# A change to a kernel

A Trainium2 kernel in Tile for eight cores. Each change is traced through the code before it is run; then its result is given, and at the end why.

## The inputs

From the reference program:

~~~python
kernel_name = 'mk_hybrid_d1_jaxref_r8_379b2b'
~~~

The reference program's inputs, by name, type and shape, before any split over the cores:

~~~text
L0_attn_a_x: bfloat16 [4, 512, 128]
L0_attn_a_Wq: bfloat16 [128, 128]
L0_attn_a_Wk: bfloat16 [128, 128]
L0_attn_a_Wv: bfloat16 [128, 128]
L0_attn_a_Wo: bfloat16 [128, 128]
L0_attn_a_bo: bfloat16 [128]
L0_attn_b_A: bfloat16 [256, 16]
L0_attn_b_Bm: bfloat16 [256, 16]
L0_attn_b_Cm: bfloat16 [16, 256]
L0_attn_b_Dv: bfloat16 [256]
L0_attn_b_W_dt: bfloat16 [256, 1]
L0_attn_b_conv_w: bfloat16 [256, 1, 3]
L0_attn_b_W_in: bfloat16 [512, 128]
L0_attn_b_W_out: bfloat16 [128, 256]
L0_ffn_Wg: bfloat16 [8, 128]
L0_ffn_bg: bfloat16 [8]
L0_ffn_bias: bfloat16 [8]
L0_ffn_W1: bfloat16 [8, 512, 128]
L0_ffn_b1: bfloat16 [8, 512]
L0_ffn_W2: bfloat16 [8, 128, 512]
L0_ffn_b2: bfloat16 [8, 128]
L0_ffn_Ws1: bfloat16 [512, 128]
L0_ffn_bs1: bfloat16 [512]
L0_ffn_Ws2: bfloat16 [128, 512]
L0_ffn_bs2: bfloat16 [128]
~~~

## The kernel

This version passes the check below.

~~~python
import ml_dtypes
import numpy as np
from concourse import bass, mybir
from concourse.kernels.custom_comms.operand import DstId, remote_transfer
from concourse.libnrt import (
    PhysicalAddress,
    get_dma_mask_from_physical,
    logical_to_physical_core_id,
)
BF = mybir.dt.bfloat16
F32 = mybir.dt.float32
AF = mybir.ActivationFunctionType
OP = mybir.AluOpType
AX = mybir.AxisListType
EPS = 1e-5
THR = 1.0
K_ID, K_NEG, K_HM, K_DM, K_N = 0, 128, 256, 272, 288
C_I0, C_I1, C_COS1, C_SIN1, C_N1 = 0, 128, 256, 768, 1280
D_COS2, D_SIN2, D_SOB, D_SPA, D_SOA, D_SPB, D_SIG, D_N2 = 0, 384, 768, 770, 772, 774, 776, 784
SLOTS = ((3, 1), (0, 1), (2, 0), (3, 2), (1, 0))
def input_shard_spec():
    return {"L0_attn_a_x": (("core_a", "core_b"), None, None)}
def build_consts():
    k = np.zeros((128, K_N), np.float32)
    k[:, K_ID : K_ID + 128] = np.eye(128)
    k[:, K_NEG : K_NEG + 128] = np.tril(np.full((128, 128), -80000.0), -1)
    for h in range(16):
        k[h * 8 : h * 8 + 8, K_HM + h] = 1
        for o in (0, 8):
            k[(64 if h < 8 else 0) + h % 8 + o, K_DM + h] = 1
    c1 = np.zeros((2, 128, C_N1), np.float32)
    c2 = np.zeros((2, 128, D_N2), np.float32)
    inv = 1.0 / 10000.0 ** (np.arange(0, 8, 2, dtype=np.float32) / 8)
    for s in range(2):
        c1[s, :, C_I0 : C_I0 + 128] = np.eye(128) * (1 - s)
        c1[s, :, C_I1 : C_I1 + 128] = np.eye(128) * s
        def table(fn, slots):
            pos = np.concatenate([SLOTS[i][s] * 128 + np.arange(128, dtype=np.float32) for i in slots])
            return fn(pos[None, :] * inv[(np.arange(128) % 8) // 2][:, None])
        c1[s, :, C_COS1 : C_COS1 + 512] = table(np.cos, (0, 1, 1, 2))
        c1[s, :, C_SIN1 : C_SIN1 + 512] = table(np.sin, (0, 1, 1, 2))
        c2[s, :, D_COS2 : D_COS2 + 384] = table(np.cos, (3, 3, 4))
        c2[s, :, D_SIN2 : D_SIN2 + 384] = table(np.sin, (3, 3, 4))
        if s == 0:
            c2[s, 0, D_SPA + 1] = 1
            c2[s, 1, D_SPB + 0] = 1
        else:
            c2[s, 1, D_SPA + 0] = 1
            c2[s, 0, D_SPB + 1] = 1
            c2[s, 0, D_SOB + 1] = 1
            c2[s, 127, D_SOA + 0] = 1
        c2[s, :, D_SIG] = s
        c2[s, :, D_SIG + 1] = 1 - s
    cv = lambda a: a.astype(ml_dtypes.bfloat16)
    return cv(k), cv(c1.reshape(256, C_N1)), cv(c2.reshape(256, D_N2))
def send_arms(tc):
    for arm in tc.SwitchCoreId([mybir.EngineType.Pool], n=512):
        rank = arm.logical % 8
        base = arm.logical - rank
        def to(r, base=base, arm=arm):
            dst = logical_to_physical_core_id(base + r, arm.node_id_4, trn_type="TRN2")
            pa = PhysicalAddress.from_phys(dst)
            src = logical_to_physical_core_id(arm.logical, arm.node_id_4, trn_type="TRN2")
            mask = get_dma_mask_from_physical(src, dst)
            return DstId(rid=pa.rid, pnc=pa.pnc), [1 << b for b in range(16) if mask >> b & 1]
        yield rank, to
def kernel(tc, ins, outs):
    nc = tc.nc
    x = ins["L0_attn_a_x"]
    out = outs[0]
    P = lambda n: ins["L0_attn_a_" + n]
    S = lambda n: ins["L0_attn_b_" + n]
    Fi = lambda n: ins["L0_ffn_" + n]
    k0, k1, k2 = build_consts()
    kc0 = nc.inline_tensor(k0, "kc0")
    kc1 = nc.inline_tensor(k1, "kc1")
    kc2 = nc.inline_tensor(k2, "kc2")
    ydr = nc.dram_tensor("ydr", [4, 512, 128], BF)
    V, A, G, T, SP = nc.vector, nc.scalar, nc.gpsimd, nc.tensor, nc.sync
    with (
        tc.manual_schedule(),
        tc.sbuf_pool(name="w", bufs=1) as wp,
        tc.sbuf_pool(name="t", bufs=2) as tp,
        tc.sbuf_pool(name="h", bufs=5) as hp,
        tc.sbuf_pool(name="p", bufs=4) as pp_,
        tc.psum_pool(name="big", bufs=2) as pbig,
        tc.psum_pool(name="sa0", bufs=1) as psa0,
        tc.psum_pool(name="sa1", bufs=1) as psa1,
        tc.psum_pool(name="sb0", bufs=1) as psb0,
        tc.psum_pool(name="sb1", bufs=1) as psb1,
    ):
        cnt = [0]
        def big():
            cnt[0] += 1
            return pbig.tile([128, 1024], F32, name=f"big{cnt[0]}", tag="big")
        turn, held = [0, 0], [False]
        def sm(j, dt=F32):
            cnt[0] += 1
            skip(j)
            k = 1 if held[0] and j == 0 else turn[j]
            return ((psa0, psa1), (psb0, psb1))[j][k].tile(
                [128, 512 if dt == F32 else 1024], dt, name=f"s{cnt[0]}", tag=f"s{j}{k}"
            )
        def skip(j):
            turn[j] = 1 - turn[j]
        def W(shape, dt, name):
            return wp.tile(shape, dt, name=name)
        def mm(o, l, r, st=True, sp=True):
            return T.matmul(o, lhsT=l, rhs=r, start=st, stop=sp, skip_group_check=True)
        xb = W([128, 4, 128], BF, "xb")
        kc = W([128, K_N], BF, "kc")
        c1 = W([128, C_N1], BF, "c1")
        c2 = W([128, D_N2], BF, "c2")
        wT = W([128, 4, 128], BF, "wT")
        W1T = W([128, 9, 512], BF, "W1T")
        W2T = W([128, 4, 9, 128], BF, "W2T")
        WinT = W([128, 512], BF, "WinT")
        w0 = W([128, 9, 512], BF, "w0")
        WoutT = W([128, 2, 128], BF, "WoutT")
        CmT = W([128, 2, 16], BF, "CmT")
        SP.dma_start(out=xb[:], in_=x[0].rearrange("(b p) d -> p b d", p=128))
        for i, n in enumerate(("Wq", "Wk", "Wv")):
            SP.dma_start_transpose(out=wT[:, i : i + 1, :], in_=P(n)[:, :])
        SP.dma_start_transpose(out=W1T[:, 8:9, :], in_=Fi("Ws1")[:, :])
        SP.dma_start_transpose(
            out=W1T[:, 0:8, :].rearrange("p e h -> p (e h)").unsqueeze(1),
            in_=Fi("W1")[:, :, :].rearrange("e h d -> (e h) d"),
        )
        SP.dma_start_transpose(out=wT[:, 3:4, :], in_=P("Wo")[:, :])
        SP.dma_start_transpose(out=W2T[:, :, 8, :], in_=Fi("Ws2")[:, :])
        for a in range(3):
            SP.dma_start(
                out=w0[:, 3 * a : 3 * a + 3, :].rearrange("p e h -> p (e h)"),
                in_=W1T[0:1, 3 * a : 3 * a + 3, :].rearrange("p e h -> p (e h)").unsqueeze(1).to_broadcast([1, 128, 1536]),
            )
        SP.dma_start_transpose(out=WinT[:].unsqueeze(1), in_=S("W_in")[:, :])
        SP.dma_start_transpose(out=WoutT[:], in_=S("W_out")[:, :])
        SP.dma_start_transpose(out=CmT[:], in_=S("Cm")[:, :])
        for e in (0, 4):
            SP.dma_start_transpose(
                out=W2T[:, :, e : e + 4, :].rearrange("p a e d -> p a (e d)"),
                in_=Fi("W2")[e : e + 4, :, :].rearrange("e d h -> (e d) h"),
            )
        s_ = A.partition_id() & 1
        A.dma_start(out=c1[:], in_=kc1[bass.ds(s_ * 128, 128), :])
        A.preload_act_table(AF.Exp)
        A.dma_start(out=c2[:], in_=kc2[bass.ds(s_ * 128, 128), :])
        G.dma_start(out=kc[:], in_=kc0[:, :])
        boB = W([128, 128], BF, "boB")
        G.dma_start(out=boB[:], in_=P("bo")[:].partition_broadcast(128))
        Wgn = W([8, 128], BF, "Wgn")
        G.dma_start(out=Wgn[:], in_=Fi("Wg")[:, :])
        gb = W([8, 2], BF, "gb")
        G.dma_start(out=gb[:, 0:1], in_=Fi("bg")[:].unsqueeze(1))
        G.dma_start(out=gb[:, 1:2], in_=Fi("bias")[:].unsqueeze(1))
        mhalf = W([128, 4], F32, "mhalf")
        V.memset(mhalf[:], -0.5)
        wz = W([128, 512], BF, "wz")
        V.memset(wz[:], 0.0)
        warm = sm(1)
        def keep_warm(n, to=None):
            for _ in range(n):
                mm((to or warm)[:, 0:512], wz[:, 0:128], wz[:])
        keep_warm(9)
        b2z = W([128, 128], BF, "b2z")
        V.memset(b2z[:], 0.0)
        CmZ = W([96, 2, 256], BF, "CmZ")
        V.memset(CmZ[:], 0.0)
        Va = W([128, 5, 16, 9], BF, "Va")
        V.memset(Va[:, 0:3, :, 8:9], 1.0)
        QA = W([128, 16, 256], BF, "QA")
        QB = W([128, 16, 128], BF, "QB")
        KL = W([128, 256], BF, "KL")
        KH = W([128, 2, 256], BF, "KH")
        V.memset(QA[64:128, 0:8, :], 0.0)
        V.memset(QB[64:128, 0:8, :], 0.0)
        G.memset(KL[64:128, :], 0.0)
        G.memset(KH[0:64, 1, :], 0.0)
        A.copy(out=QA[0:64, 8:16, :], in_=wz[0:64, 0:256].unsqueeze(1).to_broadcast([64, 8, 256]))
        gram = sm(1)
        for i in range(2):
            mm(gram[:, i * 128 : (i + 1) * 128], wT[:, i, :], wT[:, i, :])
        gsq = W([128, 256], BF, "gsq")
        A.activation(out=gsq[:], in_=gram[:, 0:256], func=AF.Square)
        A.copy(out=QB[0:64, 8:16, :], in_=wz[0:64, 0:128].unsqueeze(1).to_broadcast([64, 8, 128]))
        ST = {}
        def stats_tile(e, tag, nb):
            st = ST[tag] = W([128, nb, 9], F32, f"st{tag}")
            e.memset(st[:], 0.0)
            e.memset(st[:, :, 8:9], 128 * EPS)
        for tag in ("a0", "a1"):
            stats_tile(V, tag, 2)
        def stats(src, nb, tag, between=None):
            st = ST[tag]
            mv = tp.tile([128, nb, 2], F32, name=f"mv{tag}", tag=f"mv{nb}")
            rs = tp.tile([128, nb], F32, name=f"rs{tag}", tag=f"rs{nb}")
            for j in range(nb):
                V.bn_stats(out=st[:, j, 0:6], in_=src[:, j, :])
            if between:
                between()
            for j in range(nb):
                V.bn_aggr(out=mv[:, j, :], in_=st[:, j, :])
            G.tensor_tensor(out=rs[:], in0=mv[:, :, 1], in1=mhalf[:, 0:nb], op=OP.pow)
            return mv, rs
        def normed(dst, src, mv, rs, j):
            return V.tensor_scalar(
                out=dst, in0=src, scalar1=mv[:, j, 0:1], scalar2=rs[:, j : j + 1], op0=OP.subtract, op1=OP.mult
            )
        ident = kc[:, K_ID : K_ID + 128]
        lo = stats(xb[:, 0:2, :], 2, "a0")
        hi = stats(xb[:, 2:4, :], 2, "a1")
        HM = W([128, 16, 128], BF, "HM")
        G.tensor_copy(out=HM[:], in_=kc[:, K_HM : K_HM + 16].unsqueeze(2).to_broadcast([128, 16, 128]))
        AB = W([128, 2, 2, 16], BF, "AB")
        G.dma_start(out=AB[:, 0], in_=S("A")[:, :].rearrange("(a p) n -> p a n", p=128))
        G.dma_start(out=AB[:, 1], in_=S("Bm")[:, :].rearrange("(a p) n -> p a n", p=128))
        Wdt = W([128, 2, 2], BF, "Wdt")
        G.dma_start(out=Wdt[:, 0, :], in_=S("W_dt")[:, :].rearrange("(a p) o -> p (a o)", p=128))
        xh = W([128, 4, 128], BF, "xh")
        def norm_in(*blocks):
            for b in blocks:
                normed(xh[:, b, :], xb[:, b, :], *(lo, hi)[b // 2], b % 2)
        norm_in(0, 1)
        wR = W([128, 2, 64, 2], BF, "wR")
        wv = wT[:, 0:2, :].rearrange("p w (i two) -> p w i two", two=2)
        V.tensor_scalar(out=wR[:, :, :, 0], in0=wv[:, :, :, 1], scalar1=-1.0, scalar2=None, op0=OP.mult)
        V.tensor_copy(out=wR[:, :, :, 1], in_=wv[:, :, :, 0])
        norm_in(3, 2)
        wq, wk = wT[:, 0, :], wT[:, 1, :]
        wqr, wkr = (wR[:, i].rearrange("p i t -> p (i t)") for i in range(2))
        sg = W([128, 2], F32, "sg")
        V.tensor_copy(out=sg[:], in_=c2[:, D_SIG : D_SIG + 2])
        for i in range(2):
            V.tensor_copy(out=Va[:, 3 + i, :, 8:9], in_=sg[:, i : i + 1].unsqueeze(1).to_broadcast([128, 16, 1]))
        Fq = sm(1)
        for i in range(2):
            mm(Fq[:, i * 16 : (i + 1) * 16], gsq[:, i * 128 : (i + 1) * 128], kc[:, K_HM : K_HM + 16], i == 0, True)
        ones = W([128, 1], BF, "ones")
        V.memset(ones[:], 1.0)
        Fm = W([128, 2, 16], BF, "Fm")
        Fs = W([1, 32], F32, "Fs")
        ok = W([1, 16], F32, "ok")
        safe = W([1, 1], mybir.dt.int32, "safe")
        xs1 = big()
        xs2 = sm(0)
        for i in (1, 0, 2, 3, 4):
            o = xs1[:, i * 128 : (i + 1) * 128] if i < 3 else xs2[:, (i - 3) * 128 : (i - 2) * 128]
            b0, b1 = SLOTS[i]
            mm(o, xh[:, b0, :], c1[:, C_I0 : C_I0 + 128], True, False)
            mm(o, xh[:, b1, :], c1[:, C_I1 : C_I1 + 128], False, True)
        V.tensor_tensor(
            out=Fm[:], in0=Fq[:, 0:32].rearrange("p (i h) -> p i h", i=2),
            in1=kc[:, K_HM : K_HM + 16].unsqueeze(1).to_broadcast([128, 2, 16]), op=OP.mult,
        )
        Ft = sm(1)
        mm(Ft[0:1, 0:32], ones[:], Fm[:].rearrange("p i h -> p (i h)"))
        xT1 = W([128, 384], BF, "xT1")
        xT2 = W([128, 256], BF, "xT2")
        A.copy(out=xT1[:], in_=xs1[:, 0:384])
        V.tensor_copy(out=xT2[:], in_=xs2[:, 0:256])
        V.tensor_copy(out=Fs[:], in_=Ft[0:1, 0:32])
        V.scalar_tensor_tensor(
            out=ok[:], in0=Fs[:, 0:16], scalar=(16.0 / 70.0) ** 4, in1=Fs[:, 16:32], op0=OP.mult, op1=OP.mult
        )
        V.tensor_scalar(out=ok[:], in0=ok[:], scalar1=THR, scalar2=None, op0=OP.is_le)
        V.tensor_reduce(out=safe[:], in_=ok[:], axis=AX.X, op=OP.min)
        qk1 = W([128, 512], BF, "qk1")
        q2 = W([128, 128], BF, "q2")
        pr1, pm1, pq2 = sm(1), big(), big()
        for pp, a, b in ((pr1, wqr, wkr), (pm1, wq, wk)):
            mm(pp[:, 0:256], a, xT1[:, 0:256])
            mm(pp[:, 256:512], b, xT1[:, 128:384])
        for o, a, b in ((0, wqr, wkr), (512, wq, wk)):
            mm(pq2[:, o : o + 128], a, xT2[:, 0:128])
            mm(pq2[:, o + 128 : o + 384], b, xT2[:, 0:256])
        vp = sm(0)
        for i, xv in enumerate((xT1[:, 128:256], xT1[:, 256:384], xT2[:, 0:128], xT2[:, 128:256])):
            mm(vp[:, i * 128 : (i + 1) * 128], xv, wT[:, 2, :])
        vh = lambda i: vp[:, i * 128 : (i + 1) * 128].rearrange("p (h d) -> p h d", h=16)
        r1 = [W([128, 512], BF, f"r1{i}") for i in range(3)]
        r2 = [W([128, 384], BF, f"r2{i}") for i in range(4)]
        A.copy(out=r1[0][:], in_=pr1[:])
        V.tensor_tensor(out=r1[1][:], in0=pm1[:, 0:512], in1=c1[:, C_COS1 : C_COS1 + 512], op=OP.mult)
        safe_r = nc.values_load(
            safe[0:1, 0:1], engines=[mybir.EngineType.PE, mybir.EngineType.DVE],
            skip_runtime_bounds_check_because="only compared with zero",
        )
        V.tensor_tensor(out=r1[2][:], in0=r1[0][:], in1=c1[:, C_SIN1 : C_SIN1 + 512], op=OP.mult)
        V.tensor_tensor(out=qk1[:], in0=r1[1][:], in1=r1[2][:], op=OP.add)
        A.copy(out=r2[0][:], in_=pq2[:, 0:384])
        A.copy(out=r2[1][:], in_=pq2[:, 512:896])
        G.tensor_copy(out=KH[:, 0, :], in_=qk1[:, 256:512])
        G.dma_start(out=Wdt[:, 1, :], in_=S("Dv")[:].rearrange("(a p) -> p a", p=128))
        cwB = W([128, 256, 3], BF, "cwB")
        G.dma_start(
            out=cwB[:].rearrange("p e k -> p (e k)"),
            in_=S("conv_w")[:, :, :].rearrange("e o k -> (e o k)").partition_broadcast(128),
        )
        DvB = W([128, 256], BF, "DvB")
        G.dma_start(out=DvB[:], in_=S("Dv")[:].partition_broadcast(128))
        Winn = W([128, 2, 128], BF, "Winn")
        G.dma_start(out=Winn[:], in_=S("W_in")[256:512, :].rearrange("(a p) d -> p a d", p=128))
        def rope2():
            V.tensor_tensor(out=r2[2][:], in0=r2[0][:], in1=c2[:, D_SIN2 : D_SIN2 + 384], op=OP.mult)
            V.tensor_tensor(out=r2[3][:], in0=r2[1][:], in1=c2[:, D_COS2 : D_COS2 + 384], op=OP.mult)
            V.tensor_tensor(out=q2[:], in0=r2[2][:, 0:128], in1=r2[3][:, 0:128], op=OP.add)
            V.tensor_tensor(out=KL[0:64, :], in0=r2[2][0:64, 128:384], in1=r2[3][0:64, 128:384], op=OP.add)
            yield
            V.tensor_tensor(out=KH[64:128, 1, :], in0=r2[2][64:128, 128:384], in1=r2[3][64:128, 128:384], op=OP.add)
        def half(h0):
            return slice(0, 64) if h0 < 8 else slice(64, 128)
        def maskA(h0, n):
            r = half(h0)
            V.tensor_tensor(
                out=QA[r, h0 : h0 + n, :].rearrange("p h (b c) -> p h b c", b=2),
                in0=qk1[r, 0:256].rearrange("p (b c) -> p b c", b=2).unsqueeze(1).to_broadcast([64, n, 2, 128]),
                in1=HM[r, h0 : h0 + n, :].unsqueeze(2).to_broadcast([64, n, 2, 128]),
                op=OP.mult,
            )
        def maskB(h0, n):
            r = half(h0)
            V.tensor_tensor(
                out=QB[r, h0 : h0 + n, :], in0=q2[r, :].unsqueeze(1).to_broadcast([64, n, 128]),
                in1=HM[r, h0 : h0 + n, :], op=OP.mult,
            )
        keys = [
            [c[:, i * 128 : (i + 1) * 128] for c in cs for i in range(2)]
            for cs in ((qk1[:, 256:512], KL[:]), (KH[:, 0, :], KH[:, 1, :]))
        ]
        K_A, K_O2, K_B, K_O1 = range(4)
        neg = kc[:, K_NEG : K_NEG + 128]
        def softexp(sp, name):
            pT = pp_.tile([128, 8, 128], BF, name=name, tag="pT")
            n = 8 // len(sp)
            for i, t in enumerate(sp):
                A.activation(
                    out=pT[:, i * n : (i + 1) * n, :].rearrange("p u c -> p (u c)"), in_=t[:], func=AF.Exp, scale=0.125
                )
            return pT
        def score_tiles(i):
            return [sm(1), sm(1)] if i % 3 == 2 else [big()]
        def unit(sp, u):
            n = 8 // len(sp)
            return sp[u // n][:, u % n * 128 : (u % n + 1) * 128]
        def scoresA(g):
            sp = score_tiles(g)
            for i in range(4):
                h = 4 * g + i
                kk = keys[h // 8]
                mm(unit(sp, 2 * i), kk[K_A], QA[:, h, 128:256], True, False)
                mm(unit(sp, 2 * i), ident, neg, False, True)
                mm(unit(sp, 2 * i + 1), kk[K_O2], QA[:, h, 0:128])
            return sp
        def valuesA(g, pT):
            for i in range(4):
                h = 4 * g + i
                mm(oA[:, :, h, :], pT[:, 2 * i + 1, :], Va[:, 3:5, h, :], g == 0 and i == 0, False)
                mm(oA[:, 0, h, :], pT[:, 2 * i, :], Va[:, 0, h, :], False, True)
        keysB = (K_A, K_B, K_O1)
        def scoresB(g):
            sp = score_tiles(4 + g)
            for i in range(8):
                h, k = divmod(8 * g + i, 3)
                mm(unit(sp, i), keys[h // 8][keysB[k]], QB[:, h, :], True, k != 1)
                if k == 1:
                    mm(unit(sp, i), ident, neg, False, True)
            return sp
        def valuesB(g, pT):
            for i in range(8):
                h, k = divmod(8 * g + i, 3)
                mm(oB[:, h, :], pT[:, i, :], Va[:, k, h, :], False, k == 2)
        x1 = W([128, 2, 128], F32, "x1")
        obs = W([128, 16, 9], F32, "obs")
        WgT = W([128, 8], BF, "WgT")
        Wg2 = W([8, 128], BF, "Wg2")
        gc = W([8, 1], F32, "gc")
        def gate_weights():
            V.tensor_copy(out=gc[:], in_=Wgn[:, 0:1])
            V.tensor_scalar(out=Wg2[:], in0=Wgn[:], scalar1=gc[:], scalar2=None, op0=OP.subtract)
            V.tensor_tensor(out=Wg2[:, 0:1], in0=gb[:, 0:1], in1=gb[:, 1:2], op=OP.add)
        def gate_weights_T():
            pt = sm(0, BF)
            T.transpose(out=pt[:, 0:8], in_=Wg2[:], identity=ident[0:8, 0:8])
            V.tensor_copy(out=WgT[:], in_=pt[:, 0:8])
        A.copy(out=Va[:, 0, :, 0:8], in_=vh(0))
        for i in range(2):
            A.activation(out=Va[:, 3 + i, :, 0:8], in_=vh(1), func=AF.Copy, scale=sg[:, i : i + 1])
        A.copy(out=Va[:, 1:3, :, 0:8], in_=vp[:, 256:512].rearrange("p (b h d) -> p b h d", b=2, h=16))
        def true_max():
            MA = W([128, 256], BF, "MA")
            MB = W([128, 512], BF, "MB")
            for h in range(0, 16, 4):
                maskA(h, 4)
            for _ in rope2():
                pass
            maskB(0, 8)
            maskB(8, 8)
            pt = sm(1, BF)
            T.transpose(out=pt[:, 0:128], in_=neg, identity=ident)
            V.memset(MB[:], 0.0)
            V.tensor_copy(out=MA[:, 0:128], in_=pt[:, 0:128])
            V.tensor_copy(out=MB[:, 256:384], in_=pt[:, 0:128])
            for o, c in ((MA, 1), (MB, 0)):
                V.tensor_scalar(
                    out=o[:, 128:256], in0=sg[:, c : c + 1].to_broadcast([128, 128]), scalar1=-80000.0, scalar2=None,
                    op0=OP.mult,
                )
            bt = big()
            mx = W([128, 3, 16], F32, "mx")
            for g in range(4):
                for i in range(4):
                    o = bt[:, i * 256 : (i + 1) * 256]
                    mm(o, QA[:, 4 * g + i, 128:256], qk1[:, 256:512], True, False)
                    mm(o, ident, MA[:], False, True)
                    V.tensor_reduce(out=mx[:, 0, 4 * g + i : 4 * g + i + 1], in_=o, axis=AX.X, op=OP.max)
            for g in range(8):
                for i in range(2):
                    o = bt[:, i * 512 : (i + 1) * 512]
                    q = QB[:, 2 * g + i, :]
                    mm(o[:, 0:256], q, qk1[:, 256:512], True, False)
                    mm(o[:, 256:512], q, KL[:] if g < 4 else KH[:, 1, :], False, False)
                    mm(o, ident, MB[:], False, True)
                    V.tensor_reduce(out=mx[:, 1, 2 * g + i : 2 * g + i + 1], in_=o, axis=AX.X, op=OP.max)
            V.tensor_scalar(out=mx[:, 2, :], in0=mx[:, 0, :], scalar1=sg[:, 0:1], scalar2=None, op0=OP.mult)
            V.scalar_tensor_tensor(
                out=mx[:, 2, :], in0=mx[:, 1, :], scalar=sg[:, 1:2], in1=mx[:, 2, :], op0=OP.mult, op1=OP.add
            )
            MT = W([128, 3, 128], BF, "MT")
            V.memset(MT[:], 0.0)
            for c, h in ((64, 0), (0, 8)):
                V.tensor_scalar(out=MT[:, :, c : c + 8], in0=mx[:, :, h : h + 8], scalar1=-1.0, scalar2=None, op0=OP.mult)
                V.scalar_tensor_tensor(
                    out=MT[:, :, c + 8 : c + 16], in0=mx[:, :, h : h + 8], scalar=-1.0, in1=MT[:, :, c : c + 8],
                    op0=OP.mult, op1=OP.subtract,
                )
            pt = sm(1, BF)
            for i in range(3):
                T.transpose(out=pt[:, i * 128 : (i + 1) * 128], in_=MT[:, i, :], identity=ident)
            for r, h in ((slice(64, 80), slice(0, 8)), (slice(0, 16), slice(8, 16))):
                for i, o in enumerate((QA[:, :, 128:256], QB[:, :, :], QA[:, :, 0:128])):
                    V.tensor_tensor(
                        out=o[r, h, :], in0=pt[r, i * 128 : (i + 1) * 128].unsqueeze(1).to_broadcast([16, 8, 128]),
                        in1=kc[r, K_DM + h.start : K_DM + h.stop].unsqueeze(2).to_broadcast([16, 8, 128]), op=OP.mult,
                    )
            V.memset(qk1[64:80, 256:512], 1.0)
            V.memset(KL[64:80, :], 1.0)
            V.memset(KH[0:16, :, :], 1.0)
        with tc.If(safe_r == 0):
            true_max()
        maskA(0, 2)
        maskA(2, 2)
        sps = [scoresA(0)]
        maskA(4, 4)
        maskA(8, 4)
        maskA(12, 4)
        rope_b = rope2()
        next(rope_b)
        maskB(0, 8)
        next(rope_b, None)
        maskB(8, 8)
        skip(0)
        held[0] = True
        ov = psa0.tile([128, 512], F32, name="ov", tag="s00")
        oA = ov[:, 0:288].rearrange("p (b h d) -> p b h d", b=2, h=16)
        oB = ov[:, 288:432].rearrange("p (h d) -> p h d", h=16)
        W1p = W([128, 9, 512], BF, "W1p")
        units = [(e, t) for e in range(9) for t in range(4)]
        groups = [units[i : i + 8] for i in range(0, 36, 8)]
        xt = [[W([128, 128], BF, f"xt{f}{j}") for j in range(2)] for f in range(2)]
        wr = [[W([128, 128], BF, f"wr{f}{j}") for j in range(2)] for f in range(2)]
        def frames():
            tags = ("f00", "f01", "s0", "s1", "f10", "f11")
            st = W([128, 6, 9], F32, "stn")
            G.memset(st[:], 0.0)
            G.memset(st[:, :, 8:9], 128 * EPS)
            for i, tag in enumerate(tags):
                ST[tag] = st[:, i : i + 1, :]
            for f in range(2):
                for j in range(2):
                    G.memset(xt[f][j][:, 0:1], 1.0)
                    G.memset(wr[f][j][:], 0.0)
                    G.memset(wr[f][j][:, 8:9], 1.0)
        def post_attn(j):
            rec = tp.tile([128, 16, 1], F32, name=f"rec{j}", tag="rec")
            at = tp.tile([128, 128], BF, name=f"at{j}", tag="at")
            if j == 0:
                o = oA[:, 0]
            else:
                tot = W([128, 16, 9], F32, "tot")
                V.tensor_tensor(out=tot[:], in0=oB, in1=obs[:], op=OP.add)
                o = tot[:]
            V.reciprocal(out=rec[:], in_=o[:, :, 8:9])
            V.tensor_tensor(
                out=at[:].rearrange("p (h d) -> p h d", h=16), in0=o[:, :, 0:8], in1=rec[:].to_broadcast([128, 16, 8]),
                op=OP.mult,
            )
            if j == 0:
                V.tensor_copy(out=obs[:], in_=oA[:, 1])
            yield
            pt = sm(j, BF)
            T.transpose(out=pt[:, 0:128], in_=at[:], identity=ident)
            atT = tp.tile([128, 128], BF, name=f"atT{j}", tag="atT")
            V.tensor_copy(out=atT[:], in_=pt[:, 0:128])
            yield
            po = sm(j)
            b0, b1 = SLOTS[3 if j else 1]
            mm(po[:, 0:128], c1[:, C_I0 : C_I0 + 128], xb[:, b0, :], True, False)
            mm(po[:, 0:128], c1[:, C_I1 : C_I1 + 128], xb[:, b1, :], False, False)
            mm(po[:, 0:128], atT[:], wT[:, 3, :], False, True)
            V.tensor_tensor(out=x1[:, j, :], in0=po[:, 0:128], in1=boB[:], op=OP.add)
        class FFN:
            def __init__(self, f, j, xin, xout):
                self.f, self.j, self.xin, self.xout = f, j, xin, xout
                self.tag = f"{f}{j}"
                self.hs, self.hb, self.po = {}, {}, {}
                self.side = []
            def norm(self):
                f, j = self.f, self.j
                mv, rs = stats(self.xin[:, j : j + 1, :], 1, "f" + self.tag)
                yield
                normed(xt[f][j][:, 1:128], self.xin[:, j, 1:128], mv, rs, 0)
                yield
                pt = sm(j, BF)
                T.transpose(out=pt[:, 0:128], in_=xt[f][j][:], identity=ident)
                self.xT = W([128, 128], BF, f"xT{self.tag}")
                V.tensor_copy(out=self.xT[:], in_=pt[:, 0:128])
            def logits(self):
                j = self.j
                lg = sm(j)
                mm(lg[:, 0:8], self.xT[:], WgT[:])
                self.ls = tp.tile([128, 8], F32, name=f"ls{self.tag}", tag="ls")
                self.m8 = tp.tile([128, 8], F32, name=f"m8{self.tag}", tag="m8")
                V.tensor_copy(out=self.ls[:], in_=lg[:, 0:8])
                V.max(out=self.m8[:], in_=self.ls[:])
            def gates_a(self):
                self.th = th = tp.tile([128, 8], F32, name=f"th{self.tag}", tag="th")
                A.activation(out=th[:], in_=self.ls[:], func=AF.Tanh, scale=0.5)
            def gates_parts(self):
                f, j, th = self.f, self.j, self.th
                self.wf = W([128, 8], F32, f"wf{self.tag}")
                self.sum = W([128, 128], F32, f"acc{self.tag}")
                V.tensor_scalar(out=th[:], in0=th[:], scalar1=0.5, scalar2=0.5, op0=OP.mult, op1=OP.add)
                yield
                V.scalar_tensor_tensor(
                    out=self.wf[:], in0=self.ls[:], scalar=self.m8[:, 1:2], in1=th[:], op0=OP.is_ge, op1=OP.mult
                )
                yield
                V.tensor_copy(out=wr[f][j][:, 0:8], in_=self.wf[:])
            def gates(self):
                for _ in self.gates_parts():
                    pass
            def gates_T(self):
                f, j = self.f, self.j
                pw = sm(1 - j, BF)
                T.transpose(out=pw[:, 0:128], in_=wr[f][j][:], identity=ident)
                self.wrT = W([128, 128], BF, f"wrT{self.tag}")
                V.tensor_copy(out=self.wrT[:], in_=pw[:, 0:128])
            def up(self, g):
                self.up_mm(g)
                self.up_act(g)
            def up_mm(self, g, lo=0, hi=8):
                hb = self.hb[g] = big()
                for i, (e, t) in enumerate(groups[g]):
                    if lo <= i < hi:
                        mm(hb[:, i * 128 : (i + 1) * 128], W1p[:, e, t * 128 : (t + 1) * 128], self.xT[:])
            def up_act(self, g, lo=0, hi=8):
                hi, hb = min(hi, len(groups[g])), self.hb[g]
                if lo == 0:
                    self.ht = hp.tile([128, 8, 128], BF, name=f"h{self.tag}{g}", tag="h")
                ht = self.ht
                A.activation(
                    out=ht[:, lo:hi, :].rearrange("p i c -> p (i c)"), in_=hb[:, lo * 128 : hi * 128], func=AF.Gelu
                )
                for i in range(lo, hi):
                    self.hs[groups[g][i]] = ht[:, i, :]
            def mm(self, g, swap=False, apart=False, only=None):
                if g not in self.po:
                    po = sm(self.j ^ swap)
                    self.po[g] = [po[:, 0:128], (big() if apart else po)[:, 128:256]]
                es = [e for e, t in groups[g] if t == 3]
                for i, e in enumerate(es):
                    for t in range(4) if only in (None, i) else ():
                        mm(self.po[g][i], self.hs[e, t], W2T[:, t, e, :], t == 0 and (apart or not i), t == 3 and e != 8)
            def last(self):
                po = self.po[4][0]
                mm(po, self.wrT[:], b2z[:], False, not self.side)
                for s in self.side:
                    mm(po, ident, s[:], False, s is self.side[-1])
            def acc_side(self, g, only=None):
                po = self.po[g]
                for i, e in enumerate([e for e, t in groups[g] if t == 3]):
                    if only not in (None, i):
                        continue
                    s = W([128, 128], BF, f"sd{self.tag}{e}")
                    A.activation(
                        out=s[:], in_=po[i], func=AF.Copy, scale=self.wf[:, e : e + 1]
                    )
                    self.side.append(s)
            def acc(self, g, only=None):
                j, po = self.j, self.po[g]
                for i, e in enumerate([e for e, t in groups[g] if t == 3]):
                    if only not in (None, i):
                        continue
                    o, w = po[i], self.wf[:, e : e + 1] if e < 8 else None
                    if e == 8:
                        V.tensor_tensor(out=self.xout[:, j, :], in0=o, in1=self.sum[:], op=OP.add)
                    elif e == 1 and j == 0:
                        self.odd = W([128, 128], F32, f"odd{self.tag}")
                        V.tensor_scalar(out=self.odd[:], in0=o, scalar1=w, scalar2=None, op0=OP.mult)
                    else:
                        s = self.odd if e % 2 and j == 0 else self.sum
                        V.scalar_tensor_tensor(
                            out=s[:], in0=o, scalar=w, in1=s[:] if e else self.xin[:, j, :], op0=OP.mult, op1=OP.add
                        )
            def fold(self):
                V.tensor_tensor(out=self.sum[:], in0=self.sum[:], in1=self.odd[:], op=OP.add)
        x2 = W([128, 2, 128], F32, "x2")
        x3 = W([128, 2, 128], F32, "x3")
        x4 = W([128, 2, 128], BF, "x4")
        f1 = [FFN(0, j, x1, x2) for j in range(2)]
        f2 = [FFN(1, j, x3, x4) for j in range(2)]
        def weights1():
            for a in range(9):
                V.tensor_tensor(out=W1p[:, a, :], in0=W1T[:, a, :], in1=w0[:, a, :], op=OP.subtract)
                if a in (1, 4, 6, 7):
                    b = {1: 0, 4: 2, 6: 5, 7: 7}[a]
                    G.dma_start(
                        out=W1p[0:1, b : a + 1, :].rearrange("p e h -> p (e h)"),
                        in_=Fi("b1")[b : a + 1, :].rearrange("e h -> (e h)").unsqueeze(0),
                    )
                elif a == 8:
                    G.dma_start(out=W1p[0:1, 8, :], in_=Fi("bs1")[:].unsqueeze(0))
                yield
        def chain(*gens):
            for g in gens:
                if callable(g):
                    g()
                    yield
                else:
                    yield from g
                    yield
        Wc = W([128, 4, 256], BF, "Wc")
        WoH = W([128, 2, 128], BF, "WoH")
        wm = W([128, 1], F32, "wm")
        Wa = W([128, 128], BF, "Wa")
        Wgm = W([128, 128], BF, "Wgm")
        M1 = W([128, 128], BF, "M1")
        CmO = W([96, 128], BF, "CmO")
        CmR = W([128, 2, 96], BF, "CmR")
        zt = W([128, 2, 128], BF, "zt")
        zT = W([128, 2, 130], BF, "zT")
        stt = W([96, 2, 128], F32, "stt")
        mt = [W([96, 128], BF, f"mt{j}") for j in range(2)]
        EDG = [W([128, 128], BF, f"edg{j}") for j in range(2)]
        SPt = [W([96, 4], F32, f"spt{j}") for j in range(2)]
        su = [W([96, 128], F32, f"su{j}") for j in range(2)]
        ini = W([96, 2], F32, "ini")
        car = W([96, 1], F32, "car")
        wmR = W([128, 128], BF, "wmR")
        def weights2():
            WdR = W([128, 2, 128], BF, "WdR")
            WdB = W([128, 2, 16], BF, "WdB")
            DvW = W([128, 2, 128], BF, "DvW")
            G.tensor_copy(out=WdR[:], in_=Wdt[:, 0, :].unsqueeze(2).to_broadcast([128, 2, 128]))
            G.tensor_tensor(
                out=WdB[:], in0=AB[:, 1, :, :], in1=Wdt[:, 0, :].unsqueeze(2).to_broadcast([128, 2, 16]), op=OP.mult
            )
            yield
            G.tensor_tensor(
                out=DvW[:], in0=Winn[:], in1=Wdt[:, 1, :].unsqueeze(2).to_broadcast([128, 2, 128]), op=OP.mult
            )
            G.memset(Wa[:], 0.0)
            G.memset(Wgm[:], 0.0)
            G.memset(CmR[:], 0.0)
            G.tensor_copy(
                out=CmR[:].rearrange("p a (k n) -> p a k n", k=3)[:, :, :, 0:16],
                in_=CmT[:].unsqueeze(2).to_broadcast([128, 2, 3, 16]),
            )
            G.memset(zT[:], 0.0)
            yield
            for j in range(2):
                G.memset(EDG[j][:], 0.0)
                G.memset(SPt[j][:], 0.0)
                G.memset(su[j][:], 0.0)
            G.memset(SPt[0][0:16, 1:2], 1.0)
            G.memset(SPt[1][0:64, 0:1], 1.0)
            G.memset(car[:], 1.0)
            G.memset(ini[:], 0.0)
            for r in (32, 64):
                G.memset(ini[r : r + 16, 1:2], 1.0)
                G.tensor_copy(out=ini[r : r + 16, 0:1], in_=sg[r : r + 16, 0:1])
            yield
            V.tensor_reduce(out=wm[:], in_=WinT[:, 256:512], axis=AX.X, op=OP.add)
            V.tensor_scalar(out=wm[:], in0=wm[:], scalar1=1.0 / 256, scalar2=None, op0=OP.mult)
            yield
            pw = sm(1)
            for a in range(2):
                mm(pw[:, 0:16], WdR[:, a, :], AB[:, 0, a, :], a == 0, a == 1)
            for a in range(2):
                mm(pw[:, 16:32], Winn[:, a, :], WdB[:, a, :], False, a == 1)
            for a in range(2):
                mm(pw[:, 128:256], DvW[:, a, :], WoutT[:, a, :], False, a == 1)
            for a in range(2):
                mm(pw[0:96, 256:384], CmR[:, a, :], WoutT[:, a, :], False, a == 1)
            yield
            V.tensor_copy(out=Wgm[:, 0:16], in_=pw[:, 16:32])
            V.tensor_scalar(
                out=Wa[:, 0:96].rearrange("p (k n) -> p k n", k=3)[:, :, 0:16],
                in0=pw[:, 0:16].unsqueeze(1).to_broadcast([128, 3, 16]), scalar1=wm[:], scalar2=None, op0=OP.mult,
            )
            yield
            A.copy(out=M1[:], in_=pw[:, 128:256])
            A.copy(out=CmO[:], in_=pw[0:96, 256:384])
            yield
            G.tensor_copy(out=wmR[:], in_=wm[:].to_broadcast([128, 128]))
            for r in (32, 64):
                G.tensor_copy(out=CmZ[r : r + 16, 0, :], in_=CmZ[0:16, 0, :])
            G.tensor_scalar(out=CmZ[:, 1, :], in0=CmZ[:, 0, :], scalar1=-1.0, scalar2=None, op0=OP.mult)
            G.tensor_scalar(out=WoH[:], in0=WoutT[:], scalar1=0.5, scalar2=None, op0=OP.mult)
        def weights3():
            for k in range(3):
                G.tensor_tensor(out=Wc[:, k, :], in0=WinT[:, 0:256], in1=cwB[:, :, k], op=OP.mult)
                yield
            G.tensor_tensor(out=Wc[:, 3, :], in0=WinT[:, 256:512], in1=DvB[:], op=OP.mult)
            G.tensor_tensor(out=Wc[:, 1, :], in0=Wc[:, 1, :], in1=Wc[:, 3, :], op=OP.subtract)
        w3 = weights3()
        steps = [("A", g) for g in range(4)] + [("B", g) for g in range(6)]
        scores = lambda t: (scoresA if t[0] == "A" else scoresB)(t[1])
        side = chain(post_attn(0), f1[0].norm())
        wgen = weights1()
        SP.dma_start(out=b2z[0:8, :], in_=Fi("b2")[:, :])
        SP.dma_start(out=b2z[8:9, :], in_=Fi("bs2")[:].unsqueeze(0))
        SP.dma_start(out=CmZ[0:16, 0, :], in_=S("Cm")[:, :])
        w2 = weights2()
        vals = lambda t, p: (valuesA if t[0] == "A" else valuesB)(t[1], p)
        prev = None
        for i, (blk, g) in enumerate(steps):
            if i == 0:
                sps.append(scores(steps[1]))
            pT = softexp(sps[i], f"pT{i}")
            if prev:
                vals(*prev)
            if i in (4, 5):
                next(side)
            if i + 2 < len(steps):
                sps.append(scores(steps[i + 2]))
            if i == 5:
                next(side)
            if i == 1:
                frames()
            if i == 3:
                gate_weights()
            prev = ((blk, g), pT)
            if i == 6:
                next(side)
            for _ in range({3: 2, 4: 2, 5: 1, 6: 2}.get(i, 0)):
                next(wgen, None)
            if i in (2, 4):
                next(w2, None)
            if i == 8:
                gate_weights_T()
                keep_warm(3, sm(0))
            if i == 9:
                next(side)
                for _ in wgen:
                    pass
                next(w2)
                for _ in side:
                    pass
                a_ = f1[0]
        held[0] = False
        A.preload_act_table(AF.Gelu)
        vals(*prev)
        a_.up(0)
        zc = [zT[:, j, 1:129] for j in range(2)]
        def ssm_pre(j, ap=None, between=None):
            mv, rs = stats(x2[:, j : j + 1, :], 1, f"s{j}", between)
            yield
            normed(zt[:, j, :], x2[:, j, :], mv, rs, 0)
            yield
            pt = sm(j, BF)
            T.transpose(out=pt[:, 0:128], in_=zt[:, j, :], identity=ident)
            V.tensor_copy(out=zc[j], in_=pt[:, 0:128])
            yield
            ap = (ap or sm)(j)
            mm(ap[:, 0:128], Wa[:], zc[j])
            mm(ap[:, 128:256], wmR[:], zc[j])
            mm(ap[:, 256:384], Wgm[:], zc[j])
            dts = tp.tile([16, 128], F32, name=f"dts{j}", tag="dts")
            A.copy(out=dts[:], in_=ap[0:16, 128:256])
            yield
            V.tensor_tensor(out=su[j][0:16, :], in0=ap[0:16, 256:384], in1=dts[:], op=OP.mult)
            yield
            V.tensor_tensor_scan(
                out=stt[:, j, :], data0=ap[0:96, 0:128], data1=su[j][:], initial=ini[:, j : j + 1], op0=OP.mult, op1=OP.add
            )
        def exchange(cc, j):
            for rank, to in send_arms(tc):
                d, e = to(rank ^ 1)
                me, f = to(rank)
                par = rank & 1
                sem = cc.sems[j].sem
                tr = [
                    remote_transfer(dst_ids=[d], dma_engine_mask=e[i], remote_sem=sem, src=src, dst=dst)
                    for i, (src, dst) in enumerate(
                        [(zt[0:1, j, :], EDG[j][0:1, :]), (zt[127:128, j, :], EDG[j][1:2, :])]
                    )
                ]
                so = 2 * par if j == 0 else 1 - par
                for i, t in enumerate((d, me)[: 2 - j]):
                    m = [q for q in (e, f)[i] if q > e[1]][4 * i : 4 * i + 4]
                    for k, r in enumerate((32, 0)):
                        c = so + k * (1 - j)
                        o = 64 if j and k else 32
                        tr.append(
                            remote_transfer(
                                dst_ids=[t], dma_engine_mask=sum(m[2 * k : 2 * k + 2]), remote_sem=sem,
                                src=stt[r : r + 16, j, 127:128], dst=SPt[j][o : o + 16, c : c + 1],
                            )
                        )
                cc.remote_dma_fused(tr)
            cc.wait_inc(cc.sems[j], 10 - 4 * j, acquire=[EDG[j][:], SPt[j][:]])
        def carries():
            V.tensor_scalar(out=mt[0][:], in0=stt[:, 0, :], scalar1=SPt[0][:, 1:2], scalar2=None, op0=OP.mult)
            yield
            c = [SPt[0][32:48, k : k + 1] for k in range(4)]
            V.scalar_tensor_tensor(out=car[32:48, :], in0=c[1], scalar=c[2], in1=c[3], op0=OP.mult, op1=OP.add)
            yield
            V.tensor_scalar(
                out=mt[1][:], in0=stt[:, 1, :], scalar1=car[:], scalar2=SPt[1][:, 0:1], op0=OP.mult, op1=OP.mult
            )
        def ssm_main(j, D):
            y = sm(0)[:, 0:256]
            for e in range(2):
                es = slice(e * 128, (e + 1) * 128)
                mm(y[:, es], Wc[:, 3, es], zc[j], e == 0, False)
                mm(D[:, es], Wc[:, 0, es], zT[:, j, 0:128], e == 0, False)
                mm(D[:, es], Wc[:, 1, es], zc[j], False, False)
                mm(D[:, es], Wc[:, 2, es], zT[:, j, 2:130], False, False)
            return y
        def ssm_states(j, k, t):
            for e in range(2):
                es = slice(e * 128, (e + 1) * 128)
                mm(t[:, es], CmZ[:, k, es], mt[j][:], False, not k)
        def ssm_post(j, y, D):
            po = sm(j)
            hp_, o = po[:, 128:130], po[:, 0:128]
            def halos():
                so, sp_ = (D_SOB, D_SPA) if j == 0 else (D_SOA, D_SPB)
                mm(hp_, zt[:, 1 - j, :], c2[:, so : so + 2], False, False)
                mm(hp_, EDG[j][:], c2[:, sp_ : sp_ + 2], False, True)
            def copy():
                hl = tp.tile([128, 2], BF, name=f"hl{j}", tag="hl")
                V.tensor_copy(out=hl[:], in_=hp_)
                return hl
            mm(o, zc[j], ident, True, False)
            mm(o, zc[j], M1[:], False, False)
            if j:
                yield
                halos()
                hl = copy()
            ssm_states(j, 0, y)
            th = tp.tile([128, 256], F32, name=f"tg{j}", tag="tg")
            A.activation(out=th[:], in_=y, func=AF.Tanh, scale=0.5)
            t = tp.tile([128, 256], BF, name=f"tz{j}", tag="tz")
            if j:
                yield
            ssm_states(j, 1, D)
            yield
            if not j:
                mm(o, mt[0][:], CmO[:], False, False)
                halos()
                hl = copy()
                yield
            for e in range(2):
                es = slice(e * 128, (e + 1) * 128)
                mm(D[:, e * 128 : e * 128 + 1], Wc[:, 0, es], hl[:, 0:1], False, False)
                mm(D[:, e * 128 + 127 : e * 128 + 128], Wc[:, 2, es], hl[:, 1:2], False, e == 1)
            V.scalar_tensor_tensor(out=t[:], in0=th[:], scalar=1.0, in1=D, op0=OP.add, op1=OP.mult)
            yield
            if j:
                mm(o, mt[1][:], CmO[:], False, False)
            yield
            for e in range(2):
                mm(o, t[:, e * 128 : (e + 1) * 128], WoH[:, e, :], False, e == 1)
            V.tensor_tensor(out=x3[:, j, :], in0=o, in1=x2[:, j, :], op=OP.add)
        def run(gen):
            for _ in gen:
                pass
        a_, b_ = f1
        side = chain(post_attn(1), f1[1].norm())
        next(side)
        next(w3)
        a_.up(1)
        next(side)
        a_.logits()
        next(side)
        a_.gates_a()
        next(side)
        next(w2)
        SP.dma_start(
            out=ydr[:, :, :].rearrange("b (p c) d -> p b (c d)", p=128),
            in_=W1p[:, 8, :].unsqueeze(1).to_broadcast([128, 4, 512]),
        )
        next(w2)
        next(w2)
        a_.up(2)
        next(side)
        a_.gates()
        a_.up(3)
        next(w2)
        a_.mm(0)
        next(side)
        a_.acc(0, 0)
        a_.up(4)
        a_.mm(1)
        a_.acc(0, 1)
        b_.up(0)
        a_.mm(2, True)
        a_.acc(1)
        b_.logits()
        a_.acc(2)
        b_.up_mm(1)
        b_.gates_a()
        b_.up_act(1)
        skip(1)
        a_.gates_T()
        a_.mm(3)
        a_.mm(4)
        a_.last()
        b_.up(2)
        bg = b_.gates_parts()
        a_.acc(3)
        next(bg)
        a_.fold()
        next(bg)
        a_.acc(4)
        run(bg)
        run(w3)
        run(w2)
        shared = [EDG[0][:], EDG[1][:], SPt[0][:], SPt[1][:], ydr[:, :, :]]
        with tc.collective(replica_groups=[list(range(8))], shared_outs=shared, sems=4) as cc:
            wide = []
            def wide_ap(j):
                wide.append(big())
                return wide[0]
            side = ssm_pre(0, wide_ap)
            next(side)
            b_.up(3)
            b_.mm(0)
            b_.acc(0)
            b_.up(4)
            b_.mm(1)
            next(side)
            b_.gates_T()
            b_.acc(1, 0)
            b_.mm(2, True, only=0)
            next(side)
            b_.acc(1, 1)
            b_.mm(2, only=1)
            b_.acc_side(2)
            b_.mm(3, apart=True, only=0)
            next(side)
            b_.mm(3, only=1)
            b_.acc(3, 0)
            b_.acc(3, 1)
            next(side)
            b_.mm(4)
            b_.last()
            b_.acc(4)
            run(side)
            exchange(cc, 0)
            sB = ssm_pre(1)
            next(sB)
            wb = big()
            DA = wb[:, 512:768]
            yA = ssm_main(0, DA)
            keep_warm(4, wb)
            cg = carries()
            next(cg)
            post = ssm_post(0, yA, DA)
            next(post)
            next(sB)
            next(cg)
            next(post)
            next(sB)
            next(post)
            next(sB)
            next(post)
            next(sB)
            run(post)
            n0 = f2[0].norm()
            next(n0)
            run(sB)
            exchange(cc, 1)
            next(n0)
            a_, b_ = f2
            DB = sm(1)[:, 0:256]
            yB = ssm_main(1, DB)
            keep_warm(3, big())
            post = ssm_post(1, yB, DB)
            next(post)
            run(cg)
            run(n0)
            next(post)
            a_.up_mm(0)
            next(post)
            def send(j):
                for rank, to in send_arms(tc):
                    d, e = to(0)
                    b, s = divmod(rank, 2)
                    blk = 3 - s if j else s
                    cc.remote_dma_fused(
                        [
                            remote_transfer(
                                dst_ids=[d], dma_engine_mask=sum(e[:8]), remote_sem=cc.sems[2 + j].sem,
                                src=x4[:, j, :], dst=ydr[b, blk * 128 : blk * 128 + 128, :],
                            )
                        ]
                    )
                    if rank == 0:
                        cc.wait_inc(cc.sems[2 + j], 64, acquire=[ydr[:, :, :]])
                SP.dma_start(out=out[:, j * 256 : j * 256 + 256, :], in_=ydr[:, j * 256 : j * 256 + 256, :])
            next(post)
            a_.up_act(0)
            a_.up(1)
            next(post)
            run(post)
            a_.logits()
            n1 = b_.norm()
            next(n1)
            a_.gates_a()
            a_.up(2)
            a_.gates()
            a_.mm(0)
            a_.up(3)
            next(n1)
            a_.mm(1)
            run(n1)
            a_.up(4)
            a_.mm(2, True, only=0)
            b_.up(0)
            a_.mm(2, only=1)
            a_.acc(0)
            a_.acc(1)
            b_.logits()
            b_.up_mm(1)
            b_.up_act(1)
            b_.gates_a()
            a_.mm(3)
            a_.acc(2)
            skip(1)
            a_.gates_T()
            b_.up(2)
            a_.mm(4)
            a_.last()
            bg = b_.gates_parts()
            a_.acc(3)
            next(bg)
            a_.fold()
            next(bg)
            a_.acc(4)
            send(0)
            run(bg)
            b_.up(3)
            b_.mm(0)
            b_.acc(0)
            b_.up(4)
            b_.gates_T()
            b_.mm(1)
            b_.acc_side(1)
            b_.mm(2, True)
            b_.acc_side(2)
            b_.mm(3, apart=True)
            b_.acc(3)
            b_.mm(4, True)
            b_.last()
            b_.acc(4)
            send(1)
~~~

## The check

Each version is built for the chip and then run in the instruction-level simulator with its race detector on. The run must end, and the outputs must be finite and agree with the reference within bounds. A version can fail by a data race, a semaphore race, a deadlock, NaN or inf, wrong values, a read of memory that it has not written, or a refusal by the build. The simulator fills memory that was never written with NaN and refuses most reads of bytes that still belong to an earlier tile. Tile gives a tile its slot at its first write; tiles of one tag take their slots in the order in which the code first writes them, while other ready work may be reordered; a deadlock over slots is found when the kernel is built.

## Change 1, to the kernel above

~~~diff
--- before.py
+++ after.py
@@ -370,7 +370,7 @@
                 h, k = divmod(8 * g + i, 3)
                 mm(oB[:, h, :], pT[:, i, :], Va[:, k, h, :], False, k == 2)
         x1 = W([128, 2, 128], F32, "x1")
-        obs = W([128, 16, 9], F32, "obs")
+        obs = W([128, 2, 16, 9], F32, "obs")
         WgT = W([128, 8], BF, "WgT")
         Wg2 = W([8, 128], BF, "Wg2")
         gc = W([8, 1], F32, "gc")
@@ -484,18 +484,17 @@
             rec = tp.tile([128, 16, 1], F32, name=f"rec{j}", tag="rec")
             at = tp.tile([128, 128], BF, name=f"at{j}", tag="at")
             if j == 0:
-                o = oA[:, 0]
+                V.tensor_copy(out=obs[:], in_=oA)
+                o = obs[:, 0]
             else:
                 tot = W([128, 16, 9], F32, "tot")
-                V.tensor_tensor(out=tot[:], in0=oB, in1=obs[:], op=OP.add)
+                V.tensor_tensor(out=tot[:], in0=oB, in1=obs[:, 1], op=OP.add)
                 o = tot[:]
             V.reciprocal(out=rec[:], in_=o[:, :, 8:9])
             V.tensor_tensor(
                 out=at[:].rearrange("p (h d) -> p h d", h=16), in0=o[:, :, 0:8], in1=rec[:].to_broadcast([128, 16, 8]),
                 op=OP.mult,
             )
-            if j == 0:
-                V.tensor_copy(out=obs[:], in_=oA[:, 1])
             yield
             pt = sm(j, BF)
             T.transpose(out=pt[:, 0:128], in_=at[:], identity=ident)
@@ -742,6 +741,9 @@
                 vals(*prev)
             if i in (4, 5):
                 next(side)
+            if i == 5:
+                next(wgen)
+                next(wgen)
             if i + 2 < len(steps):
                 sps.append(scores(steps[i + 2]))
             if i == 5:
@@ -753,13 +755,12 @@
             prev = ((blk, g), pT)
             if i == 6:
                 next(side)
-            for _ in range({3: 2, 4: 2, 5: 1, 6: 2}.get(i, 0)):
+            for _ in range({3: 2, 4: 1, 6: 2}.get(i, 0)):
                 next(wgen, None)
             if i in (2, 4):
                 next(w2, None)
             if i == 8:
-                gate_weights_T()
-                keep_warm(3, sm(0))
+                keep_warm(2, sm(0))
             if i == 9:
                 next(side)
                 for _ in wgen:
@@ -771,6 +772,7 @@
         held[0] = False
         A.preload_act_table(AF.Gelu)
         vals(*prev)
+        gate_weights_T()
         a_.up(0)
         zc = [zT[:, j, 1:129] for j in range(2)]
         def ssm_pre(j, ap=None, between=None):
~~~

### Trace

1. The hunks, in order.
 - `obs` grows from `[128, 16, 9]` to `[128, 2, 16, 9]` F32.
 - `post_attn(0)` copies all of `oA` (PSUM, tile `ov`, tag `s00`) to `obs` first and works from `obs[:, 0]`. `post_attn(1)` adds `obs[:, 1]` to `oB`. The trailing copy of `oA[:, 1]` goes.
 - At `i == 5` two `next(wgen)` are added before the scores.
 - The `range` dictionary drops one `wgen` step at 4 and one at 5.
 - At `i == 8`, `gate_weights_T()` goes (one `sm(0, BF)`), and `keep_warm(3, sm(0))` becomes `keep_warm(2, sm(0))`.
 - `gate_weights_T()` now stands after `vals(*prev)` and before `a_.up(0)`, with `held[0]` already False.

2. Space and shapes of `obs`. It was 16·9·4 = 576 bytes per partition and is now 1152, so growth is 576 bytes. `oA` is `ov[:, 0:288]` viewed as (2, 16, 9), and 2·16·9 = 288, so `V.tensor_copy(out=obs[:], in_=oA)` has equal shapes. VectorE may read PSUM and write SBUF. The add takes `oB` from PSUM and `obs[:, 1]` from SBUF, so only one tensor input is in PSUM.

3. Are both halves of `oA` complete when copied? The first `next(side)` runs at i = 4, after `vals(*prev)` with prev = ("A", 3). `valuesA(3)` covers heads 12 to 15, and its matmuls write `oA[:, :, h, :]` and then `oA[:, 0, h, :]`. Groups 0 to 2 were issued at i = 1, 2, 3. Tile orders the copy behind those writes as read-after-write on `ov`. `valuesB` starts at i = 5 in the same bank, and the Trainium skill says Tile serializes a same-bank pair of two engines within a tensor. The copy is thus kept apart from those writes.

4. Accumulation bits. Only `g == 0 and i == 0` in `valuesA` starts with the flag. It clears the bank's bits, and the `oB` columns 288 to 431 begin clear. The first `valuesB` matmul for each head overwrites and later ones add. The change alters none of these flags.

5. The `wgen` count. `weights1` yields 9 times. Before, 2 + 2 + 1 + 2 = 7 steps were taken by i = 6. Now i = 3 takes 2, i = 4 takes 1, i = 5 takes 2, i = 6 takes 2: again 7. The two `next(wgen)` without a default are steps 4 and 5, so no StopIteration arises. At i = 9 the `for _ in wgen` loop finishes it, before `a_.up(0)` reads `W1p`.

6. The gate weights. `Wg2` is filled by `gate_weights()` at i = 3, long before the moved transpose. `WgT` is first read by `a_.logits()`, after the moved call. The producer still precedes the consumer, so the value side is sound.

7. Which slot does the moved `sm(0, BF)` get? `sm` calls `skip(j)` first and then takes `k = 1 if held[0] and j == 0 else turn[j]`. `turn[0]` by hand:
 - start 0; `xs2 = sm(0)` gives 1; `vp = sm(0)` gives 0; the explicit `skip(0)` gives 1.
 - `true_max`, the score tiles and `weights2` use only `sm(1)` or `big()`.
 - `ov` is then placed by name in `psa0`, tag `s00`, `bufs=1`.

8. Calls while `held[0]` is True all land on `s01`, but still flip the turn. `post_attn(0)` takes `pt` (to 0) and `po` (to 1). `f1[0].norm()` takes `pt` (to 0). In the passing code `gate_weights_T` took it to 1 and `keep_warm`'s `sm(0)` to 0. In the changed code only the `keep_warm` tile remains, taking it to 1. `for _ in side: pass` at i = 9 confirms that all of `post_attn(0)` and the norm run inside the loop.

9. After the loop `held[0] = False`. In the changed code `gate_weights_T` flips 1 to 0, so k = 0 and its `pt` is tag `s00` in `psa0`: the single slot that `ov` holds. In the passing code the first unheld `sm(0)` was in `a_.logits()`, flipping 0 to 1, hence `s01`, and by then `post_attn(1)` had been started.

10. Is `ov` finished when `pt` is first written? Its last reader is `V.tensor_tensor(out=tot[:], in0=oB, ...)` in `post_attn(1)`. That generator is made after `a_.up(0)`, and its first step is the `next(side)` following `run`'s definition. So the read of `oB` comes later in program order than the moved transpose. `vals(*prev)` only finishes the writes to `oB`; it does not end the life of `ov`.

11. The cycle. `T.transpose(out=pt[:, 0:128 range...])` is in the code `out=pt[:, 0:8]`; it needs slot `s00`, so it waits for the release of `ov`. The release waits for `tot` on VectorE. On VectorE `V.tensor_copy(out=WgT[:], in_=pt[:, 0:8])` is written before `tot` and waits for that transpose. The queue of VectorE is strict FIFO by the Trainium skill, so in written order `tot` cannot pass the copy. On TensorE the transpose likewise sits before `a_.up(0)`.

12. Could reordering break the cycle? `tot` depends only on `oB` and `obs`, so a scheduler free to hoist it above the `WgT` copy could release `ov`. The kernel opens `tc.manual_schedule()`, which by its name keeps the written order; its implementation is not printed. That is the one remaining uncertainty. Two tiles sharing the slot silently is excluded, since Tile gives out a slot only after release.

13. Later turns. After the moved call `turn[0]` is 0, the same as in the passing code at that point. `a_.logits()` and everything after it therefore get the same slots as before.

14. Weighing. The wider `obs`, the earlier copy and the shifted `wgen` steps hold. The moved `gate_weights_T` lands on `s00` while `ov` still awaits its `oB` read, and the next VectorE instructions close a wait cycle independent of timing. The forecast is a slot deadlock, most likely found at the build.

Verdict before the run: it deadlocks (chance of passing: 8 in 100).

### Result

The version deadlocked.

~~~text
concourse.bass_interp.DeadlockException: Deadlock detected!
Tile s31_840 (needed by I-841, InstMatmult from kernel.py::383) is waiting for a slot of tag 's00' of pool 'sa0' (bufs=1); all of that tag's slots are held by ov_502.
If the tiles on a line above must be live at the same time, raise bufs= for their tag or give some of them another tag.
Core 0, ins I-842, InstTensorCopy from kernel.py::384 deadlocked waiting for instruction I-841, InstMatmult from kernel.py::383 to complete in instruction I-842
Core 0, ins I-844, InstMatmult from kernel.py::109 deadlocked waiting for instruction I-841, InstMatmult from kernel.py::383 to start in instruction I-844
Core 0, ins I-845, InstMatmult from kernel.py::109 deadlocked waiting for instruction I-844, InstMatmult from kernel.py::109 to start in instruction I-845
Core 0, ins I-846, InstMatmult from kernel.py::109 deadlocked waiting for instruction I-844, InstMatmult from kernel.py::109 to start in instruction I-846
Core 0, ins I-848, InstMatmult from kernel.py::109 deadlocked waiting for instruction I-844, InstMatmult from kernels/tile
~~~

## Trying a fix

Steps 9 to 11 found this: `s31_840` is the `pt` of the moved `gate_weights_T`, I-841 its transpose and I-842 the `WgT` copy, blocked by `ov_502` on `s00`. The repair is to give `pt` slot `s01` without moving the call or changing turn parity.

~~~diff
--- before.py
+++ after.py
@@ -770,8 +770,8 @@
                     pass
                 a_ = f1[0]
-        held[0] = False
         A.preload_act_table(AF.Gelu)
         vals(*prev)
         gate_weights_T()
+        held[0] = False
         a_.up(0)
         zc = [zT[:, j, 1:129] for j in range(2)]
~~~

With `held[0]` still True, `pt` lands on `s01`, whose previous tile is the norm's `pt`, already read by the copy to `xT00`. The turn still flips to 0, so `a_.logits()` takes `s01` after the `WgT` copy and later slots match the passing kernel. `vals(*prev)` allocates nothing. The residual risk is a second fault hidden by the deadlock, in the wider `obs` or the shifted `wgen` steps; both trace clean, so a pass is likely. Chance of passing: 93 in 100.

The patched version passed the check.

The run confirms that the tile of `gate_weights_T()` no longer waits for `ov`, and that the wider `obs` and the shifted `wgen` steps pass together with it; the patched version was not run on a chip. The patch cures the fault for the check. It gives up no part of the change, since the call stays after `vals(*prev)`. No hunk was tested alone. The same could be had by requesting tag `s01` by name for this tile and flipping the turn.

## Why change 1 failed

The deciding rule is one slot per tag with `bufs=1`, held until the last access to its tile; the code gives the `bufs=1`, and the message names `ov_502` as the holder. In the kernel that passes first, the call ran at `i == 8` with `held[0]` True, so `k` was 1 whatever the turn. That flag kept every `sm(0)` of the loop off `s00`. Between `held[0] = False` and the read of `oB` in `post_attn(1)` the passing kernel takes no `sm(0)`; change 1 takes one there, with the turn at 0. The written order held on VectorE, so the `oB` read could not come before the `WgT` copy.

On a chip. The build stops while the instructions are being ordered, so no program exists and nothing reaches a chip.

The trace in hindsight. Step 9 decided it, with step 10 giving the later `oB` read. Step 8 has the order wrong: "`f1[0].norm()` takes `pt` (to 0)" and the `keep_warm` tile "taking it to 1". The `keep_warm` tile comes at `i == 8` and takes the turn to 0; the norm's `pt` comes at `i == 9` and takes it to 1. Likewise in the passing code `gate_weights_T` took it to 0, `keep_warm` to 1 and the norm to 0. Both end values stand. Step 3 credits the same-bank ordering to "the Trainium skill"; it is a rule of Tile itself. Step 12's doubt about reordering is settled: the written order held.

To carry over. When a call that takes a pool tile is moved across a flag that steers slot choice, recount the turn at its new place and check that no remaining use of the slot's present holder waits, through data or through the order of a queue, for the new tile.
